# A change to a kernel

A Trainium2 kernel in raw Bass. Each change is traced through the code before it is run; then its result is given, and at the end why.

## The kernel

This version passes the check below. Parts that the changes do not touch are left out, as marked.

~~~python
import concourse.bass as bass
from concourse import mybir
from contextlib import ExitStack
import math
def gnn_kernel(nc, x, src, dst, etype, ew, bases, w_comp, h_bias, W1, b1, out):
    f32, bf16, f16 = mybir.dt.float32, mybir.dt.bfloat16, mybir.dt.float16
    i32, u32, u16 = mybir.dt.int32, mybir.dt.uint32, mybir.dt.uint16
    ALU = mybir.AluOpType
    ACT = mybir.ActivationFunctionType
    AX = mybir.AxisListType
    P = 128
    N, D = x.shape
    E = src.shape[0]
    R, NB = w_comp.shape
    FT = D // P
    NT = -(-N // P)
    XROWS = [min(P, N - P * i) for i in range(NT)]
    EP, EC = 125, E // 125
    assert EP * EC == E
    ECUT = [(0, 112), (112, EP)]
    PAD_DST = float(1 << 20)
    EPS = 1e-5
    HUP = 2.0 ** 11
# ... lines 24 to 50 stand in the diff
    TILE_AT = [r for r in range(NTI) for _ in range(SLOTS[r])]
    C0 = -(-SL // P)
    SLP = C0 * P
    REP = 14
    WMAX = max(WIN)
    UN = 8
    ROW = 2 * D + P
    BQ = 4
    BATCHES = [(s, min(BQ, S0[r] + SLOTS[r] - s), r) for r in range(NTI) for s in range(S0[r], S0[r] + SLOTS[r], BQ)]
# ... lines 60 to 66 stand in the diff
    VEARLY = 3
    SLV = NVAL * VB
    rec_d = nc.dram_tensor("edge_records", [E + P, 4], f32, kind="Internal").ap()
    tab0_d = nc.dram_tensor("rows_layer0", [N, ROW], f16, kind="Internal").ap()
# ... lines 71 to 74 left out
    with ctx:
        def sb(name, shape, dt):
            return ctx.enter_context(nc.sbuf_tensor(name, shape, dt))
        def sem(name):
            return ctx.enter_context(nc.semaphore(name))
# ... lines 80 to 84 left out
        zt = [z.bitcast(f16).rearrange("p (s f b n) -> p s f b n", s=2, f=FT, b=NB) for z in zt_words]
        gath = sb("gath", [P, UN, ROW], f16)
        gath_flat = gath[:, :, :].rearrange("p k d -> p (k d)")
        oh_r = gath_flat.bitcast(bf16).rearrange("p (k d) -> p k d", k=UN)[:, :, 2 * D:ROW]
        room_c = sb("room_c", [P, NT * N // 2], f32)
        C = room_c[:, :].bitcast(f16).rearrange("p (a d) -> p a d", a=NT)
        u_t = sb("u_t", [P, NT, D], f32)
# ... lines 92 to 104 left out
        slots = sb("slots", [1, SLP // WPACK], i32)
        sel = sb("sel", [P, SRING, BQ, NB * WMAX], f32)
        sel_parts = sel[:, :, :, :].rearrange("p r k c -> p (r k c)").bitcast(f16).rearrange(
            "p (r k c n) -> p r k c n", r=SRING, k=BQ, n=2)
# ... lines 109 to 115 stand in the diff
        ident_b = ident[:, :].bitcast(bf16).rearrange("p (c k) -> p c k", k=2)[:, :, 1]
        ones = sb("ones", [P, P], f32)
        ones_b = ones[:, :].bitcast(bf16).rearrange("p (c k) -> p c k", k=2)[:, :, 1]
        part_f = sb("part_f", [P, 1], f32)
        zeros = sb("zeros", [P, 1], f32)
# ... lines 121 to 135 left out
        SC_V, SC_W, SC_U, SC_BASE, NSC = range(5)
# ... lines 137 to 140 left out
        scale, unscale = scale_i[:, :].bitcast(f32), unscale_i[:, :].bitcast(f32)
        unscale_x = sb("unscale_x", [P, 1], f32)
        def carve(words, at=0):
            state = [at]
            def take(dt, n):
                a = state[0]
                state[0] += n if dt in (f32, i32, u32) else -(-n // 2)
                assert state[0] <= words.shape[1], (state[0], words.shape)
                return words[:, a:state[0]].bitcast(dt)
# ... lines 150 to 161 stand in the diff
        part_i = take_z(i32, 1)
        blk_i = take_z(i32, 1)
        ident_fac = take_z(bf16, 2 * P).rearrange("p (s c) -> p s c", s=2)
        blk, wc, wbm = take_z(f32, 1), take_z(f32, NB), take_z(f32, 4)
        wblk = take_z(f32, 4 * NB).rearrange("p (t b) -> p t b", b=NB)
# ... lines 167 to 174 stand in the diff
        take_h = carve(x1_t[:, :, :].rearrange("p k d -> p (k d)"))
        e_src, e_dst, e_typ = (take_h(i32, EC)[0:EP, :] for _ in range(3))
        e_wt = carve(h_t[:, :])(f32, EC)[0:EP, :]
# ... lines 178 to 189 stand in the diff
        rec = rec_w[0:EP, :].rearrange("p (c k) -> p c k", k=4)
        row_f, same, pack_f = rec_w[0:1, 0:SLP], rec_w[0:1, SLP:2 * SLP], rec_w[0:1, 2 * SLP:2 * SLP + SLP // WPACK]
        take_g = carve(gath_flat.bitcast(f32), 5 * ROW // 2)
        win_c, valid, dloc_f, code_f = (take_g(f32, SLV) for _ in range(4))
        have, ok3 = take_g(f32, 1), take_g(f32, 3)
        ok = take_g(f32, 1)
        PS = ctx.enter_context(nc.psum_tensor("PS", [P, 8, D], f32))
        CB, PB, MB, IB = 4, 5, 6, 7
        iota_n = PS[:, IB, 0:P]
        def table_of(i):
# ... lines 200 to 205 stand in the diff
        NM = 3 * NB * FT
# ... lines 207 to 213 stand in the diff
            STEPS[n - SQ_SETUP].append(("sqb", n))
        STEPS[NB - SQ_SETUP].append(("sqw", 0))
        STEPS[SC_AT].append(("largest", 0))
        STEPS[SC_AT + 2].append(("scale", 0))
        for f in range(FT):
            STEPS[WT_AT + f].append(("wt", f))
        for v in range(VEARLY, NVAL):
            STEPS[VB * v - 22].append(("types", v))
# ... lines 222 to 230 stand in the diff
            q = m = 0
            ends = {}
            for s in range(SL):
                r = TILE_AT[s]
                t_g = max(t_g, t_done[s - UN] + 2.0 if s >= UN else 0.0) + GATHER
                t_pe = max(t_pe, t_g + LAND, t_free if s == S0[r] else 0.0) + edge_units(s)
# ... lines 237 to 244 stand in the diff
                until = max(t_g, t_done[s + 1 - UN] + 2.0 if s + 1 >= UN else 0.0) + GATHER + LAND
# ... lines 246 to 252 stand in the diff
                    must = 0 if s == LAST[r] else max(0, -(-(left - RESERVE * stops) // max(1, due - s - stops)))
                    if due - s <= 1:
                        must = left
                    begin = t_pe
                    if m == 0:
                        begin = max(begin, t_ready[q], t_last + 16.0)
# ... lines 259 to 267 left out
                    t_pe = begin + n
# ... lines 269 to 278 left out
            at = SL
# ... lines 280 to 318 left out
        s_ident = sem("s_ident")
# ... lines 320 to 323 left out
        s_ohlt = sem("s_ohlt")
        s_cntmm = sem("s_cntmm")
# ... lines 326 to 356 left out
        s_gathered = [sem(f"s_gathered{k}") for k in range(UN)]
        s_used = sem("s_used")
# ... lines 359 to 364 stand in the diff
        s_cand = sem("s_cand")
        s_cst = sem("s_cst")
        s_own = sem("s_own")
        s_degp = sem("s_degp")
        s_deg = sem("s_deg")
# ... lines 370 to 469 left out
        def _(sp):
# ... lines 471 to 530 left out
            for q in range(NT - 1):
                i = PORDER[q]
                sp.wait_ge(s_uev, q + 1)
                for d, n, p in halves(i):
                    sp.dma_start(u_t[p:p + n, i, :], x1_d[d:d + n, :]).then_inc(s_back[i], 16)
# ... lines 536 to 545 left out
        def _(pool):
# ... lines 547 to 549 left out
            g.memset(past, 0.0).then_inc(s_iota, 1)
            pool.wait_ge(s_iota, 3)
            g.memset(past[:, 1:2], PAD_DST).then_inc(s_rec, 1)
# ... lines 553 to 559 stand in the diff
            last.then_inc(s_iota, 1)
            pool.wait_ge(s_rec_out, 48)
            pool.wait_ge(s_offs, 1)
            for c in range(C0):
                pool.indirect_dma_start(
                    out=padr[:, c, :, :].rearrange("p e k -> p (e k)"), out_offset=None, in_=rec_d[:, :],
                    in_offset=bass.IndirectOffsetOnAxis(ap=offs[:, c:c + 1], axis=0)).then_inc(s_padr, 16)
# ... lines 567 to 569 left out
            with pool.If(any_order > 0):
                with pool.Fori(0, EC) as j:
                    pool.wait_ge(s_any_v, j * 8 + 5)
                    pool.nop(nofuse=True)
                    pool.indirect_dma_start(
                        out=gath[0:EP, 0, :], out_offset=None, in_=tab0_d[:, :],
                        in_offset=bass.IndirectOffsetOnAxis(ap=any_src[:, 0:1], axis=0)).then_inc(s_any_g, 16)
                    pool.indirect_dma_start(
                        out=any_wc[:, :], out_offset=None, in_=w_comp[:, :],
                        in_offset=bass.IndirectOffsetOnAxis(ap=any_typ[:, 0:1], axis=0)).then_inc(s_any_g, 16)
# ... lines 580 to 593 left out
        def _(act):
# ... lines 595 to 600 left out
            for lo, hi in ((0, 112), (112, EP - 1)):
                act.dma_start(e_nxt[lo:hi, :],
                              dst[1 + EC * lo:1 + EC * hi].rearrange("(p c) -> p c", c=EC)).then_inc(s_enxt, 16)
            act.dma_start(e_nxt[EP - 1:EP, 0:EC - 1], dst[1 + (EP - 1) * EC:E].rearrange("(p c) -> p c", p=1)).then_inc(s_enxt, 16)
# ... lines 605 to 608 left out
            a.copy(rec[:, :, 1], e_dst).then_inc(s_rec, 1)
            act.wait_ge(s_edges, 96)
            for k, t in ((0, e_src), (2, e_typ), (3, e_wt)):
                a.copy(rec[:, :, k], t).then_inc(s_rec, 1)
            act.wait_ge(s_rec, 5)
            for lo, hi in ECUT:
                act.dma_start(rec_d[0:E, :].rearrange("(p c) k -> p (c k)", p=EP)[lo:hi, :], rec_w[lo:hi, :]).then_inc(s_rec_out, 16)
            act.dma_start(rec_d[E:E + P, :], past).then_inc(s_rec_out, 16)
# ... lines 617 to 619 left out
            act.wait_ge(s_stat0, 1)
            a.activation(rstd[:, :], mv[:, :, 1], ACT.Sqrt, bias=eps0_t[:, :], scale=HUP ** -2).then_inc(s_sd0, 1)
# ... lines 622 to 627 stand in the diff
                a.activation(x_in[0:r, i, :], x_in[0:r, i, :], ACT.Relu, bias=nmr[0:r, i:i + 1],
                             scale=rstd[0:r, i:i + 1]).then_inc(s_h0, 1)
# ... lines 630 to 632 left out
            def val_hi(v):
                act.wait_ge(s_valf, v + 1)
# ... lines 635 to 640 stand in the diff
                    t, k = base_in[:, n + 2, :, :].rearrange("p f o -> p (f o)"), SQ_BASE + n
                else:
                    act.wait_ge(s_win, 16)
                    t, k = w_in.rearrange("p c i -> p (c i)"), SQ_W
# ... lines 645 to 648 left out
                val_hi(v)
            act.wait_ge(s_sqt[0], 1)
# ... lines 651 to 658 stand in the diff
                    for h in range(2):
                        act.wait_ge(s_any_z, j * 2 + (h + 1))
                        act.nop(nofuse=True)
                        for f in range(FT):
                            a.copy(any_zt[:, f, :, TN * h:TN * (h + 1)], zbank(f)).then_inc(s_any_zc, 1)
                    act.wait_ge(s_any_p, j + 1)
                    act.nop(nofuse=True)
                    a.copy(any_msg, PS[0:EP, PB, :]).then_inc(s_any_msg, 1)
                act.wait_ge(s_any_xi, 1)
                for bank in range(FT):
                    clear(bank, s_any_zero)
                act.wait_ge(s_any_out, 96 * NT)
# ... lines 671 to 694 stand in the diff
                if n >= 2:
                    act.wait_ge(s_blo, n - 1)
                a.activation(base_hl[:, n, 0, :, :], base_in[:, n + 2, :, :], ACT.Copy,
                             scale=scale[:, SC_BASE:SC_BASE + 1]).then_inc(s_bhi, 1)
            def split_w(f):
                act.wait_ge(s_wtr, f + 1)
                a.activation(w1t[:, 0, f, :], PS[:, MB, :], ACT.Copy, scale=scale[:, SC_W:SC_W + 1]).then_inc(s_whi, 1)
            def normalise(q):
# ... lines 703 to 708 left out
                a.activation(h_t[0:r, :], x1_t[0:r, q % 2, :], ACT.Relu, bias=nmr[0:r, q:q + 1],
                             scale=rstd[0:r, q:q + 1]).then_inc(s_h1, 1)
# ... lines 711 to 754 left out
        def _(dve):
            v = nc.vector
            chain = [0]
            def link(ins):
                ins.then_inc(s_link, 1)
                chain[0] += 1
                dve.wait_ge(s_link, chain[0])
# ... lines 762 to 772 left out
            v.tensor_scalar(ident[:, :], iota_f[:, :], part_f[:, :], None, ALU.is_equal).then_inc(s_ident, 1)
            for s in range(2):
                for h in range(2):
                    there = slice(TN * h, TN * (h + 1))
                    v.tensor_scalar(ident_fac[there, s, :], iota_f[there, :], part_f[there, :], 1.0 if s == h else FAC,
# ... lines 778 to 787 stand in the diff
            link(last)
            link(v.tensor_tensor(steps, v3.unsqueeze(2).to_broadcast([P, C0, NTI]),
                                 start_v.unsqueeze(1).to_broadcast([P, C0, NTI]), ALU.is_ge))
            link(v.tensor_tensor(prod, steps, d_base.unsqueeze(1).to_broadcast([P, C0, NTI]), ALU.mult))
# ... lines 792 to 798 left out
                link(v.bn_aggr(mv[0:r, i, :], stats[0:r, :]))
# ... lines 800 to 806 stand in the diff
            link(v.tensor_tensor(prod, steps, d_v.unsqueeze(1).to_broadcast([P, C0, NTI]), ALU.mult))
            link(v.reduce_sum(off_f, prod, AX.X))
            link(v.scalar_tensor_tensor(off_f, v3, float(P), off_f, ALU.mult, ALU.add))
            link(v.tensor_scalar(off_f, off_f, float(E), 0.0, ALU.min, ALU.max))
# ... lines 811 to 817 left out
            v.tensor_reduce(sq[:, SQ_WC:SQ_WC + 1], wc, AX.X, ALU.max, apply_absolute_value=True).then_inc(s_sq0, 1)
# ... lines 819 to 821 left out
            link(v.tensor_scalar(blk_i, part_i, R.bit_length() - 1, None, ALU.logical_shift_right))
            link(v.tensor_copy(blk, blk_i))
# ... lines 824 to 830 stand in the diff
            for c in range(C0):
                v.tensor_scalar(padr[:, c, :, 1], padr[:, c, :, 1], bw_f[:, c:c + 1], None, ALU.subtract).then_inc(s_loc, 1)
            for c in range(C0):
                v.tensor_copy(typ16[:, c, :], padr[:, c, :, 2]).then_inc(s_loc, 1)
            def low(i):
                dve.wait_ge(s_h0hi, i + 1)
                t = table_of(i)
                v.tensor_tensor(t[:, 1, :], x_in[0:XROWS[i], i, :], t[:, 0, :], ALU.subtract).then_inc(s_h0lo, 1)
# ... lines 839 to 974 left out
            with dve.If(any_order > 0):
# ... lines 976 to 982 left out
                with dve.Fori(0, EC) as j:
# ... lines 984 to 994 left out
                    for i in range(NT):
                        for h, t in enumerate(PAIR[i]):
                            there, k = slice(TN * h, TN * (h + 1)), COL[i] // P
                            v.tensor_scalar(any_s[:, i, there], iota_f[0:EP, 0:TN], float(TN * t), any_srcf, ALU.add, ALU.is_equal)
                            last = v.tensor_scalar(any_d[:, k, there], iota_f[0:EP, 0:TN], float(TN * t), any_dstf, ALU.add,
# ... lines 1000 to 1008 left out
                    for i in range(NT):
                        r = ROWS[i]
                        dve.wait_ge(s_any_x, j * NT + (i + 1))
                        v.tensor_tensor(any_x[0:r, i, :], PS[0:r, MB, :], any_x[0:r, i, :], ALU.add).then_inc(s_any_xa, 1)
                    for i in range(NT):
                        dve.wait_ge(s_any_c, j * NT + (i + 1))
                        v.tensor_tensor(any_c[:, i, :], PS[:, 0:3, :].rearrange("p k n -> p (k n)")[:, 0:N], any_c[:, i, :],
                                        ALU.add).then_inc(s_any_ca, 1)
                    dve.wait_ge(s_any_xa, j * NT + NT)
                    dve.wait_ge(s_any_ca, j * NT + NT)
                v.reduce_sum(any_deg, any_c, AX.X).then_inc(s_any_xi, 1)
                dve.wait_ge(s_any_xi, 1)
                v.tensor_copy(deg[:, :], any_deg)
                for i in range(NT):
                    r = ROWS[i]
                    dve.wait_ge(s_any_out, 32 * (2 * i + 1))
                    v.tensor_tensor(any_x[0:r, i, :], x_row[0:r, :], any_x[0:r, i, :], ALU.add).then_inc(s_any_fin, 1)
                for i in range(NT):
# ... lines 1027 to 1029 left out
                    dve.wait_ge(s_any_out, 64 * NT + 32 * i + 16)
                    dve.wait_ge(s_any_fin, NT + 2 * i + 1)
# ... lines 1032 to 1060 stand in the diff
                link(v.tensor_reduce(bound[:, SC_BASE:SC_BASE + 1], sq_all[:, SQ_BASE:SQ_BASE + NB], AX.X, ALU.max))
                v.tensor_copy(bound[:, SC_W:SC_W + 1], sq_all[:, SQ_W:SQ_W + 1])
                link(v.scalar_tensor_tensor(bound[:, SC_U:SC_U + 1], sq_all[:, SQ_W:SQ_W + 1], HH, sq_all[:, SQ_B:SQ_B + 1],
                                            ALU.mult, ALU.add))
                link(v.tensor_scalar(bound[:, SC_U:SC_U + 1], bound[:, SC_U:SC_U + 1], 2.0, None, ALU.mult))
                powers(SC_W, NSC)
                v.tensor_scalar(unscale_x[:, :], unscale[:, SC_V:SC_V + 1], unscale[:, SC_BASE:SC_BASE + 1],
                                1.0 / (HUP * ZDOWN), ALU.mult, ALU.mult).then_inc(s_scaled, 1)
                dve.wait_ge(s_scaled, 1)
            def split_base(n):
                dve.wait_ge(s_bhi, n + 1)
                v.scalar_tensor_tensor(base_hl[:, n, 1, :, :], base_in[:, n + 2, :, :], scale[:, SC_BASE:SC_BASE + 1],
                                       base_hl[:, n, 0, :, :], ALU.mult, ALU.subtract).then_inc(s_blo, 1)
            def split_w(f):
                dve.wait_ge(s_whi, f + 1)
                v.scalar_tensor_tensor(w1t[:, 1, f, :], PS[:, MB, :], scale[:, SC_W:SC_W + 1], w1t[:, 0, f, :],
                                       ALU.mult, ALU.subtract).then_inc(s_wlo, 1)
            def layer1(q):
# ... lines 1079 to 1086 left out
                v.scalar_tensor_tensor(x1, PS[0:r, PB, :], unscale_x[0:r, :], x1, ALU.mult, ALU.add).then_inc(s_x1, 1)
# ... lines 1088 to 1096 left out
            def turned(q):
                r = ROWS[PORDER[q]]
                hi, lo = (hT_t[:, s, :, 0:r] for s in range(2))
                dve.wait_ge(s_hhi, q + 1)
                v.tensor_tensor(lo, PS[:, MB, :].rearrange("p (f n) -> p f n", f=FT)[:, :, 0:r], hi,
                                ALU.subtract).then_inc(s_hlo, 1)
            def add_b(q):
                i = PORDER[q]
                r = ROWS[i]
                dve.wait_ge(s_u, q + 1)
# ... lines 1107 to 1113 stand in the diff
                v.tensor_scalar(dis_up[:, :], deg[:, :], scale[:, SC_U:SC_U + 1], None, ALU.mult)
                v.tensor_scalar(deg_p[:, :], deg[:, :], unscale[:, SC_U:SC_U + 1], None, ALU.mult).then_inc(s_dis, 1)
                dve.wait_ge(s_dis, 1)
            def scaled_u(q):
# ... lines 1118 to 1120 left out
                v.scalar_tensor_tensor(u_part(i, 1)[0:r, :], u_t[0:r, i, :], dis_up[0:r, i:i + 1], u_part(i, 0)[0:r, :],
                                       ALU.mult, ALU.subtract).then_inc(s_uev, 1)
# ... lines 1123 to 1159 left out
            for j in range(NT):
# ... lines 1161 to 1164 left out
                x1 = final(j)[0:r, :]
                v.tensor_tensor(x1, out_tmp(j)[0:r, :], x1, ALU.add).then_inc(s_res, 1)
# ... lines 1167 to 1177 stand in the diff
            def largest(n):
                pe.wait_ge(s_sqd[n], 1)
                mm(PS[:, MB, 0:NSQ], ones[0:NSQ, :], sq_diag[0:NSQ, :], start=True, stop=True).then_inc(s_sqall[n], 1)
            pe.wait_ge(s_sq0, 2)
            columns_of(0)
            pe.wait_ge(s_loc, 2 * C0)
            for c in range(C0):
                mm(PS[0:1, CB, P * c:P * (c + 1)], w_f[:, c:c + 1], ident[:, :], start=True, stop=True)
                last = mm(PS[0:1, PB, P * c:P * (c + 1)], low_f[:, c:c + 1], ident[:, :], start=True, stop=True)
            last.then_inc(s_slotmm, 1)
            for bank, field in ((1, 1), (2, 0), (3, 3)):
                for c in range(C0):
                    last = tr(PS[:, bank, P * c:P * (c + 1)], padr[:, c, :, field], ident[:, :])
                last.then_inc(s_tr, 1)
# ... lines 1192 to 1195 left out
            mm(PS[:, 0, 2:3], ones[0:1, :], same[:, SL:SL + 1], start=True, stop=True).then_inc(s_okmm, 1)
            def types(k):
                shared_free(pe, ("types", k))
                for j in range(VB // 4):
                    for t in range(4):
                        s = VB * k + 4 * j + t
                        last = mm(PS[R * t:R * (t + 1), MB, P * j:P * (j + 1)], ident_b[:, s % P:s % P + 1].to_broadcast([P, R]),
                                  typ16[:, s // P, :], start=True, stop=True)
                last.then_inc(s_types, 1)
            def look(k):
                shared_free(pe, ("look", k))
                for j in range(VB // 4):
                    for s in range(3):
                        last = mm(PS[:, MB, 4 * NB * j:4 * NB * (j + 1)], oh_t[:, k % 2, j, :], wparts[:, s, :],
                                  start=(s == 0), stop=(s == 2))
                last.then_inc(s_look, 1)
            pe.wait_ge(s_wparts, 1)
            for k in range(VEARLY):
                types(k)
                look(k)
# ... lines 1216 to 1222 stand in the diff
                    for h in range(2):
                        pe.wait_ge(s_any_sel, j * 2 + (h + 1))
# ... lines 1225 to 1228 left out
                        for f in range(FT):
                            last = mm(PS[:, f, :], any_h[:, P * f:P * (f + 1)], any_sel.rearrange("p b n -> p (b n)"),
                                      start=True, stop=True)
                        last.then_inc(s_any_z, 1)
                    pe.wait_ge(s_any_zc, j * (2 * FT) + 2 * FT)
                    pe.nop(nofuse=True)
                    for b in range(NB):
                        for f in range(FT):
                            last = mm(PS[0:EP, PB, :], any_zt[:, f, b, 0:EP], base_in[:, b + 2, f, :],
                                      start=(b == f == 0), stop=(b == NB - 1 and f == FT - 1))
                    last.then_inc(s_any_p, 1)
                    pe.wait_ge(s_any_msg, j + 1)
                    pe.nop(nofuse=True)
                    for i in range(NT):
# ... lines 1243 to 1245 left out
                        mm(PS[0:ROWS[i], MB, :], any_d[:, COL[i] // P, 0:ROWS[i]], any_msg, start=True, stop=True).then_inc(s_any_x, 1)
                    for i in range(NT):
# ... lines 1248 to 1250 left out
                        for k in range(3):
                            n = min(D, N - D * k)
                            last = mm(PS[:, k, 0:n], any_s[:, i, :], any_d.rearrange("p a d -> p (a d)")[:, D * k:D * k + n],
                                      start=True, stop=True)
                        last.then_inc(s_any_c, 1)
# ... lines 1256 to 1260 left out
            window = {}
            def slot_windows(s):
                lo = s // WPACK
                k = min(WLOAD, LAST[TILE_AT[s]] // WPACK + 1 - lo)
                words = nc.values_load_multi_w_load_instructions(
                    slots[0:1, lo:lo + k], engines=bass.OrderedEngineSet([pe.engine]), min_val=0,
# ... lines 1267 to 1273 stand in the diff
                here, k = n % SRING, s - BATCHES[n][0]
# ... lines 1275 to 1294 stand in the diff
                        pe.wait_ge(s_x1, q)
                for m in range(lo, hi):
                    b, f, k = m // (3 * FT), m // 3 % FT, m % 3
                    t, u = ((0, 0), (0, 1), (1, 0))[k]
                    last = mm(PS[0:r, PB, :], zt[q % 2][:, t, f, b, 0:r], base_hl[:, b, u, f, :], start=(m == 0), stop=(m == NM - 1))
                if hi == NM:
                    last.then_inc(s_prod, 1)
            def turn(q):
# ... lines 1303 to 1305 left out
                for f in range(FT):
                    last = tr(PS[:, MB, P * f:P * f + r], h_t[0:r, P * f:P * (f + 1)], ident[0:r, 0:r])
                last.then_inc(s_htr, 1)
            def project(q):
# ... lines 1310 to 1314 left out
                for f in range(FT):
                    for s, t in ((0, 0), (0, 1), (1, 0)):
                        last = mm(PS[0:r, MB, :], hT_t[:, s, f, 0:r], w1t[:, t, f, :],
                                  start=(f == s == t == 0), stop=(f == FT - 1 and s == 1))
                last.then_inc(s_u, 1)
            def turn_w(f):
                shared_free(pe, ("wt", f))
                for c in range(FT):
                    last = tr(PS[:, MB, P * c:P * (c + 1)], w_in[:, c, P * f:P * (f + 1)], ident[:, :])
# ... lines 1324 to 1349 left out
            def gcn(j, qs):
# ... lines 1351 to 1359 left out
                def one(q, t, lhs):
                    i = PORDER[q]
                    first = q == t == 0 and lhs is C
                    there = C[0:ROWS[i], i, COL[j]:COL[j] + r] if lhs is C else cext[0:ROWS[i], lhs, i, COL[j]:COL[j] + r]
                    return mm(PS[0:r, FBANK[j], :], there, u_part(i, t)[0:ROWS[i], :], start=first, stop=True,
                              skip_group_check=not first)
# ... lines 1366 to 1371 left out
                with pe.If(any_order > 0):
                    pe.wait_ge(s_cext, 32)
                    for q in qs:
                        for t in range(2):
                            for k in range(2):
# ... lines 1377 to 1384 stand in the diff
                if step is not None:
                    step(NT - 1)
                for _ in range(2 if step is not None else 1):
# ... lines 1388 to 1394 left out
def kernel(**inputs):
# ... lines 1396 to 1401 left out
    for name in _INS:
        a = _np.ascontiguousarray(inputs[name])
        arrays[f"in_{name}_dram"] = a
        args.append(nc.dram_tensor(f"in_{name}_dram", a.shape, _mybir.dt.from_np(a.dtype), kind="ExternalInput").ap())
    shape = inputs["x"].shape
    args.append(nc.dram_tensor("out_0_dram", shape, _mybir.dt.float32, kind="ExternalOutput").ap())
# ... lines 1408 to 1410 left out
~~~

## The check

Each version is built for the chip and then run in the instruction-level simulator with its race detector on. The run must end, and the outputs must be finite and agree with the reference within bounds. A version can fail by a data race, a semaphore race, a deadlock, NaN or inf, wrong values, a read of memory that it has not written, or a refusal by the build. The simulator fills memory that was never written with NaN and refuses most reads of bytes that still belong to an earlier tile.

## Change 1, to the kernel above

~~~diff
--- before.py
+++ after.py
@@ -24,27 +24,34 @@
     ZDOWN = 2.0 ** -27
     FAC = 4096.0
     TN = 64
+    QN = 32
     HA = NT // 2
-    NTI = 2 * NT
-    PORDER = [5, 4, 6, 9, 3, 7, 2, 8, 1, 0]
-    PAIR = [(2 * p, NTI - 1 - 2 * p) for p in range(NT)]
-    PAIR_OF = [t // 2 if t % 2 == 0 else (NTI - 1 - t) // 2 for t in range(NTI)]
-    TORDER = [t for p in PORDER for t in sorted(PAIR[p])]
-    TROWS = [min(TN, N - TN * t) for t in range(NTI)]
-    ROWS = [TN + TROWS[b] for a, b in PAIR]
-    assert all(TROWS[a] == TN for a, b in PAIR)
+    NH = 2 * NT
+    NTI = 2 * NH
+    PORDER = [2, 5, 4, 6, 9, 3, 7, 8, 1, 0]
+    PAIR = [(2 * p, NH - 1 - 2 * p) for p in range(NT)]
+    PAIR_OF = [t // 2 if t % 2 == 0 else (NH - 1 - t) // 2 for t in range(NH)]
+    TORDER = [2 * t + k for p in PORDER for t in sorted(PAIR[p]) for k in range(2)]
+    TROWS = [min(QN, N - QN * t) for t in range(NTI)]
+    HROWS = [min(TN, N - TN * t) for t in range(NH)]
+    ROWS = [TN + HROWS[b] for a, b in PAIR]
+    assert all(HROWS[a] == TN for a, b in PAIR) and min(TROWS) > 0
     COL = [0] * NT
     for n, i in enumerate(sorted(range(NT), key=lambda i: -ROWS[i])):
         COL[i] = P * n
+    def half_col(t):
+        return COL[PAIR_OF[t]] + TN * (t % 2)
+    def place(t):
+        return TN * (t // 2 % 2) + QN * (t % 2)
     def tile_col(t):
-        return COL[PAIR_OF[t]] + TN * (t % 2)
+        return COL[PAIR_OF[t // 2]] + place(t)
     def halves(i):
-        return [(TN * t, TROWS[t], TN * (t % 2)) for t in PAIR[i]]
+        return [(TN * t, HROWS[t], TN * (t % 2)) for t in PAIR[i]]
     def share(i):
-        lo, hi = (math.sqrt(min(TN * k, N) / N) for k in (i, i + 1))
+        lo, hi = (math.sqrt(min(QN * k, N) / N) for k in (i, i + 1))
         return hi - lo
     SLOTS = [-(-int(E * share(i) + 2.0 * math.sqrt(E * share(i) * (1 - share(i)))) // P) for i in TORDER]
-    WIN = [min(TN, 3 + math.ceil(1.2 * P * 2 * math.sqrt(N * min(TN * (i + 1), N)) / E)) for i in TORDER]
+    WIN = [min(TROWS[i], 3 + math.ceil(1.2 * P * 2 * math.sqrt(N * min(QN * (i + 1), N)) / E)) for i in TORDER]
     S0 = [sum(SLOTS[:r]) for r in range(NTI)]
     SL = sum(SLOTS)
     LAST = [S0[r] + SLOTS[r] - 1 for r in range(NTI)]
@@ -60,7 +67,7 @@
     BATCH_AT = [n for n, (s, k, r) in enumerate(BATCHES) for _ in range(k)]
     SRING = 3
     WPACK, WBITS, WLOAD = 4, 6, 6
-    assert TN <= 1 << WBITS
+    assert QN <= 1 << WBITS
     VB = 8
     VN = SLP // VB
     NVAL = -(-SL // VB)
@@ -109,7 +116,7 @@
         oh_ad = sb("oh_ad", [P, SRING, BQ, HA * WMAX], bf16)
         oh_t = sb("oh_t", [P, 2, VB // 4, P], bf16)
         val_f = sb("val_f", [P, 2, VB, NB], f32)
-        c_i = sb("c_i", [P, 2, HA * TN], i32)
+        c_i = sb("c_i", [P, 2, HA * QN], i32)
         wparts = sb("wparts", [P, 3, 4 * NB], bf16)
         rel = sb("rel", [P, 1], f32)
         ident = sb("ident", [P, P], f32)
@@ -150,12 +157,13 @@
             return take
         take_z, take_u, take_c = carve(zt_words[0]), carve(u_t[:, :, :].rearrange("p t d -> p (t d)")), carve(room_c[:, :])
         x_in = take_u(f32, NT * D).rearrange("p (t d) -> p t d", d=D)
-        w_in = u_t[:, 0:FT, :]
+        w_in = u_t[:, 1:FT + 1, :]
+        rest_t = u_t[:, PORDER[-1], :].rearrange("p (f b n) -> p f b n", f=2, b=NB)
+        assert PORDER[-1] == 0
         TZ = 5
         table_z = take_z(f16, TZ * 2 * D).rearrange("p (t s d) -> p t s d", s=2, d=D)
         table_c = take_c(f16, (NT - TZ) * 2 * D).rearrange("p (t s d) -> p t s d", s=2, d=D)
-        oh_lt = take_c(bf16, NTI * EC)[0:EP, :].rearrange("p (r c) -> p r c", c=EC)
-        past = take_c(f32, 4)
+        oh_lt = room_c[0:EP, 0:(NTI - 1) * EC // 2].bitcast(bf16).rearrange("p (r c) -> p r c", c=EC)
         t_i = take_z(i32, EC)[0:EP, :]
         ga = take_z(bf16, EC)[0:EP, :]
         iota_i = take_z(i32, P)
@@ -167,8 +175,6 @@
         take_w = carve(w1t[:, :, :, :].rearrange("p s f o -> p (s f o)").bitcast(f32))
         padr = take_w(f32, C0 * P * 4).rearrange("p (c e k) -> p c e k", c=C0, k=4)
         start_v, base_v, win_v, d_base, d_win, a_v, d_v, cnt_v = (take_w(f32, NTI) for _ in range(8))
-        steps = take_w(f32, C0 * NTI).rearrange("p (c r) -> p c r", c=C0)
-        prod = take_w(f32, C0 * NTI).rearrange("p (c r) -> p c r", c=C0)
         v3, base_p, win_p, off_f, w_f, bw_f, low_f = (take_w(f32, C0) for _ in range(7))
         offs = take_w(u32, C0)
         iota_f = take_w(f32, P)
@@ -178,12 +184,14 @@
         take_h3 = carve(hT_t[:, :, :, :].rearrange("p s f n -> p (s f n)").bitcast(f32))
         e_nxt = take_h3(i32, EC)[0:EP, :]
         viol_s = take_h3(f32, 1)[0:EP, :]
+        past = take_h3(f32, 4)
         b_row = sel[:, :, :, :].rearrange("p r k c -> p (r k c)")[0:1, 0:D]
         squares = val[:, :, :].rearrange("p t b -> p (t b)")
         junk = squares[:, SLV * NB - FT * D // 2:].bitcast(bf16)
         take_v = carve(squares[:, 0:SLV * NB - FT * D // 2], VEARLY * VB * NB)
         side_f, tile_f = take_v(f32, SLV), take_v(f32, SLV)
         tile_s = take_v(u32, SLV)
+        steps, prod = (take_v(f32, C0 * NTI).rearrange("p (c r) -> p c r", c=C0) for _ in range(2))
         take_g = carve(gath_flat.bitcast(f32))
         viol = take_g(f32, EC)[0:EP, :]
         rec_w = take_g(f32, EC * 4)
@@ -200,6 +208,8 @@
             return table_z[0:XROWS[i], i, :, :] if i < TZ else table_c[0:XROWS[i], i - TZ, :, :]
         def zbank(f):
             return PS[:, f, :].rearrange("p (b n) -> p b n", n=TN)
+        sums = PS[:, 0:FT, :].rearrange("p f (u b n) -> p f u b n", u=2, n=QN)
+        tile_counts = PS[:, CB, 0:HA * QN].rearrange("p (a n) -> p a n", n=QN)
         NV = 20
         STEPS = [[] for _ in range(SL + NV)]
         PROD = [[] for _ in range(SL + NV)]
@@ -207,7 +217,8 @@
         SQ_SETUP, SC_AT, BS_AT, WT_AT = 3, 11, 15, 38
         for r in range(NTI):
             STEPS[LAST[r]].append(("flush", r))
-            STEPS[LAST[r] + (3 if r + 1 < NTI else 1)].append(("own", r))
+            if r % 2:
+                STEPS[LAST[r] + (3 if r + 1 < NTI else 1)].append(("own", r // 2))
         for n in range(NB):
             STEPS[BS_AT + 5 * n // 2].append(("bsplit", n))
         for n in range(SQ_SETUP, NB):
@@ -222,9 +233,9 @@
             STEPS[VB * v - 19].append(("look", v))
         STEPS[SL + 1].append(("deg", 0))
         def place_products():
-            GATHER, LAND, FREE, READY, RESERVE, FIRST = 5.8, 12.0, 26.0, 15.0, 26, 34
+            GATHER, LAND, FREE, READY, RESERVE, FIRST = 5.8, 12.0, 20.0, 12.0, 22, 34
             def edge_units(s):
-                return 12 * (NB * WIN[TILE_AT[s]] / D + 0.02) + 0.4
+                return 3.6
             t_pe = t_g = 0.0
             t_done, t_free, t_ready, t_last = [], 0.0, {}, 0.0
             extra = [0.0] * (SL + NV)
@@ -237,8 +248,8 @@
                 t_done.append(t_pe)
                 if s == LAST[r]:
                     t_free = t_pe + FREE
-                    if r % 2:
-                        t_ready[r // 2] = t_pe + READY
+                    if r % 4 == 3:
+                        t_ready[r // 4] = t_pe + READY
                 t_pe += extra[s]
                 if s + 1 == SL:
                     break
@@ -246,7 +257,7 @@
                 if s == LAST[r]:
                     until = max(until, t_free)
                 while q < NT - 1 and q in t_ready and (q or s >= FIRST):
-                    due = LAST[2 * q + 4] if q + 2 < NT else SL
+                    due = LAST[4 * q + 8] if q + 2 < NT else SL
                     stops = sum(s < x < due for x in LAST)
                     left = NM - m
                     have = left + NM * sum(k in t_ready for k in range(q + 1, NT - 1))
@@ -359,6 +370,7 @@
         s_mask = sem("s_mask")
         s_sel = sem("s_sel")
         s_hi = sem("s_hi")
+        s_rest = sem("s_rest")
         s_lo = sem("s_lo")
         s_zero = sem("s_zero")
         s_ci = sem("s_ci")
@@ -553,7 +565,7 @@
             for r, i in enumerate(TORDER):
                 before = TORDER[r - 1] if r else None
                 g.memset(start_v[:, r:r + 1], float(S0[r]))
-                g.memset(d_base[:, r:r + 1], float(TN * i - (TN * before if r else 0)))
+                g.memset(d_base[:, r:r + 1], float(QN * i - (QN * before if r else 0)))
                 g.memset(d_win[:, r:r + 1], float(WIN[r] - (WIN[r - 1] if r else 0)))
             for r in range(NTI):
                 last = g.memset(win_c[:, S0[r]:S0[r] + SLOTS[r] if r + 1 < NTI else SLV], float(WIN[r]))
@@ -622,6 +634,8 @@
             act.wait_ge(s_nmr0, 1)
             def high(i):
                 act.wait_ge(s_h0, i + 1)
+                if i == TZ:
+                    act.wait_ge(s_cntmm, 1)
                 a.copy(table_of(i)[:, 0, :], x_in[0:XROWS[i], i, :]).then_inc(s_h0hi, 1)
             for i in range(NT):
                 r = XROWS[i]
@@ -635,6 +649,10 @@
                 a.copy(val_parts[:, VB * v:VB * (v + 1), :, 1], val_f[:, v % 2, :, :]).then_inc(s_valhi, 1)
             def clear(bank, done):
                 a.copy(PS[:, bank, :], zeros[:, 0:1].to_broadcast([P, D])).then_inc(done, 1)
+            def clear_banks(lo, hi):
+                a.copy(PS[:, lo:hi, :].rearrange("p f d -> p (f d)"), zeros[:, 0:1].to_broadcast([P, (hi - lo) * D])).then_inc(s_zero, 1)
+            def clear_counts():
+                a.copy(PS[:, CB, 0:HA * QN], zeros[:, 0:1].to_broadcast([P, HA * QN])).then_inc(s_zero, 1)
             def squares_of(n):
                 if n < NB:
                     act.wait_ge(s_bin[n], 16)
@@ -651,8 +669,9 @@
             for n in range(SQ_SETUP):
                 squares_of(n)
             act.wait_ge(s_flag, 1)
-            for bank in range(FT + 1):
-                clear(bank, s_zero)
+            clear_banks(0, 2)
+            clear_banks(2, FT)
+            clear_counts()
             any_order = act.value_load(flag[0:1, 0:1], min_val=0, max_val=1)
             with act.If(any_order > 0):
                 with act.Fori(0, EC) as j:
@@ -671,24 +690,25 @@
             act.wait_ge(s_tab0, 16 * (NT + 3))
             act.dma_start(w_in, W1.rearrange("(c p) i -> p c i", p=P)).then_inc(s_win, 16)
             def flush(r):
-                i, q, h = TORDER[r], r // 2, TORDER[r] % 2
-                n, at = TROWS[i], tile_col(i)
-                if r % 2 == 0 and q >= 2:
+                i, q = TORDER[r], r // 4
+                n, at, to = TROWS[i], tile_col(i), place(i)
+                if r % 4 == 0 and q >= 2:
                     act.wait_ge(s_prod, q - 1)
-                if r == 2:
+                if r == 4:
                     act.wait_ge(s_blo, NB)
                 act.wait_ge(s_used, LAST[r] + 1)
-                for f in range(FT):
-                    a.activation(zt[q % 2][:, 0, f, :, TN * h:TN * (h + 1)], zbank(f), ACT.Copy, scale=ZDOWN).then_inc(s_hi, 1)
-                for f in range(FT):
-                    act.wait_ge(s_lo, FT * r + f + 1)
-                    clear(f, s_zero)
+                for h in range(2):
+                    for f in (2 * h, 2 * h + 1):
+                        a.activation(zt[q % 2][:, 0, f, :, to:to + QN], sums[:, f, 1, :, :], ACT.Copy, scale=ZDOWN).then_inc(s_hi, 1)
+                for h in range(2):
+                    act.wait_ge(s_lo, FT * r + 2 * h + 2)
+                    clear_banks(2 * h, 2 * h + 2)
                 act.wait_ge(s_ci, r + 1)
-                clear(CB, s_zero)
+                clear_counts()
                 act.wait_ge(s_cand, r + 1)
                 for k in range(2):
                     a.copy(C[:, HA * k:HA * (k + 1), at:at + n],
-                           c_i[:, k, :].rearrange("p (a d) -> p a d", d=TN)[:, :, 0:n]).then_inc(s_cst, 1)
+                           c_i[:, k, :].rearrange("p (a d) -> p a d", d=QN)[:, :, 0:n]).then_inc(s_cst, 1)
             def split_base(n):
                 if n == 0:
                     act.wait_ge(s_scaled, 1)
@@ -778,10 +798,11 @@
                                     ALU.is_equal, ALU.mult).then_inc(s_ident_fac, 1)
             v.tensor_scalar(iota_n, iota_f[:, :], 1.0, None, ALU.add)
             dve.wait_ge(s_edst, 32)
-            link(v.tensor_scalar(t_i, e_dst, TN.bit_length() - 1, None, ALU.logical_shift_right))
+            link(v.tensor_scalar(t_i, e_dst, QN.bit_length() - 1, None, ALU.logical_shift_right))
             link(v.tensor_copy(ga, t_i))
-            for r, i in enumerate(TORDER):
-                v.tensor_scalar(oh_lt[:, r, :], ga, float(i), None, ALU.is_lt).then_inc(s_ohlt, 1)
+            for k, i in enumerate(i for i in TORDER if i):
+                v.tensor_scalar(oh_lt[:, k, :], ga, float(i), None, ALU.is_lt).then_inc(s_ohlt, 1)
+            v.memset(cnt_v, 0.0)
             dve.wait_ge(s_iota, 4)
             for c in range(C0):
                 last = v.tensor_scalar(v3[:, c:c + 1], part_f[:, :], float(P * c), None, ALU.add)
@@ -800,7 +821,13 @@
             moments0(0)
             moments0(1)
             dve.wait_ge(s_cntmm, 1)
-            link(v.reduce_sum(cnt_v, PS[:, 0, 0:NTI * 20].rearrange("p (r c) -> p r c", c=20), AX.X))
+            first = TORDER.index(0)
+            for lo, hi in ((0, min(first, 20)), (min(first, 20), first), (first, max(first, 20)), (max(first, 20), NTI - 1)):
+                if lo < hi:
+                    to = lo + (lo >= first)
+                    there = PS[:, lo // 20, 20 * (lo % 20):20 * (lo % 20 + hi - lo)].rearrange("p (r c) -> p r c", c=20)
+                    last = v.reduce_sum(cnt_v[:, to:to + hi - lo], there, AX.X)
+            link(last)
             link(v.scalar_tensor_tensor(a_v, start_v, -float(P), cnt_v, ALU.mult, ALU.add))
             v.tensor_copy(d_v[:, 0:1], a_v[:, 0:1])
             link(v.tensor_tensor(d_v[:, 1:NTI], a_v[:, 1:NTI], a_v[:, 0:NTI - 1], ALU.subtract))
@@ -824,7 +851,7 @@
             dve.wait_ge(s_padr, 16 * C0)
             v.tensor_copy(low_f, padr[:, :, 0, 1])
             link(v.tensor_tensor(w_f, padr[:, :, 0, 1], base_p, ALU.subtract))
-            link(v.tensor_scalar(bw_f, win_p, -1.0, float(TN), ALU.mult, ALU.add))
+            link(v.tensor_scalar(bw_f, win_p, -1.0, float(QN), ALU.mult, ALU.add))
             link(v.tensor_tensor(w_f, w_f, bw_f, ALU.min))
             link(v.tensor_scalar(w_f, w_f, 0.0, None, ALU.max))
             link(v.tensor_tensor(bw_f, base_p, w_f, ALU.add))
@@ -1032,29 +1059,39 @@
                     v.tensor_tensor(any_stage, any_c[:, i, :], any_stage, ALU.subtract).then_inc(s_any_fin, 1)
                 dve.wait_ge(s_any_out, 96 * NT)
             def flush(r):
-                i, q, h = TORDER[r], r // 2, TORDER[r] % 2
-                for f in range(FT):
-                    hi, lo = (zt[q % 2][:, s, f, :, TN * h:TN * (h + 1)] for s in range(2))
-                    dve.wait_ge(s_hi, FT * r + f + 1)
-                    v.scalar_tensor_tensor(lo, zbank(f), ZDOWN, hi, ALU.mult, ALU.subtract).then_inc(s_lo, 1)
+                i, q = TORDER[r], r // 4
+                to = place(i)
+                for h in range(2):
+                    hi, lo = (zt[q % 2][:, s, 2 * h:2 * h + 2, :, to:to + QN] for s in range(2))
+                    cross, main = (sums[:, 2 * h:2 * h + 2, u, :, :] for u in range(2))
+                    for f in range(2):
+                        dve.wait_ge(s_hi, FT * r + 2 * h + f + 1)
+                        if r or h:
+                            dve.wait_ge(s_lo, FT * r + 2 * h + f - 1)
+                        v.scalar_tensor_tensor(rest_t[:, f, :, :], main[:, f, :, :], ZDOWN, hi[:, f, :, :], ALU.mult,
+                                               ALU.subtract).then_inc(s_rest, 1)
+                    for f in range(2):
+                        dve.wait_ge(s_rest, FT * r + 2 * h + f + 1)
+                        v.scalar_tensor_tensor(lo[:, f, :, :], cross[:, f, :, :], ZDOWN, rest_t[:, f, :, :], ALU.mult,
+                                               ALU.add).then_inc(s_lo, 1)
                 if r:
                     dve.wait_ge(s_cst, 2 * r)
-                v.tensor_copy(c_i[:, 0, :], PS[:, CB, 0:HA * TN]).then_inc(s_ci, 1)
+                v.tensor_copy(c_i[:, 0, :], PS[:, CB, 0:HA * QN]).then_inc(s_ci, 1)
                 dve.wait_ge(s_ci, r + 1)
                 v.tensor_scalar(c_i[:, 1, :], c_i[:, 0, :], int(FAC).bit_length() - 1, None, ALU.logical_shift_right)
                 v.tensor_scalar(c_i[:, 0, :], c_i[:, 0, :], int(FAC) - 1, None, ALU.bitwise_and).then_inc(s_cand, 1)
-            def own(r):
-                i = TORDER[r]
-                n, col = TROWS[i], tile_col(i)
-                dve.wait_ge(s_cst, 2 * r + 2)
+            def own(k):
+                i = TORDER[2 * k] // 2
+                n, col = HROWS[i], half_col(i)
+                dve.wait_ge(s_cst, 4 * k + 4)
                 mine = C[:, PAIR_OF[i], col:col + n]
                 at = TN * (i % 2)
                 v.tensor_tensor(mine, mine, ident[:, at:at + n], ALU.add).then_inc(s_own, 1)
-                dve.wait_ge(s_own, r + 1)
-                if r:
-                    dve.wait_ge(s_deg, r)
+                dve.wait_ge(s_own, k + 1)
+                if k:
+                    dve.wait_ge(s_deg, k)
                 v.reduce_sum(deg_p[:, :], C[:, :, col:col + n], AX.X).then_inc(s_degp, 1)
-                dve.wait_ge(s_degp, r + 1)
+                dve.wait_ge(s_degp, k + 1)
                 v.tensor_tensor(deg[:, :], deg[:, :], deg_p[:, :], ALU.add).then_inc(s_deg, 1)
             def scales():
                 columns_read(1)
@@ -1107,7 +1144,7 @@
                 v.scalar_tensor_tensor(u_t[0:r, i, :], PS[0:r, MB, :], unscale[0:r, SC_W:SC_W + 1], b1_t[0:r, :],
                                        ALU.mult, ALU.add).then_inc(s_ub, 1)
             def degrees():
-                dve.wait_ge(s_deg, NTI)
+                dve.wait_ge(s_deg, NH)
                 v.tensor_scalar(deg[:, :], deg[:, :], 1.0, None, ALU.max).then_inc(s_degsum, 1)
                 dve.wait_ge(s_sqrt, 1)
                 link(v.reciprocal(deg[:, :], deg_p[:, :]))
@@ -1167,11 +1204,12 @@
         @block.tensor
         def _(pe):
             mm, tr = nc.tensor.matmul, nc.tensor.transpose
-            pe.wait_ge(s_ohlt, NTI)
-            pe.wait_ge(s_ident, 1)
+            pe.wait_ge(s_ohlt, NTI - 1)
             for j in range(EC // 20):
-                last = mm(PS[:, 0, 0:NTI * 20], ones_b[0:EP, :], oh_lt[:, :, 20 * j:20 * (j + 1)], start=(j == 0),
-                          stop=(j == EC // 20 - 1))
+                for bank, lo in enumerate(range(0, NTI - 1, 20)):
+                    hi = min(NTI - 1, lo + 20)
+                    last = mm(PS[:, bank, 0:(hi - lo) * 20], ones_b[0:EP, :], oh_lt[:, lo:hi, 20 * j:20 * (j + 1)],
+                              start=(j == 0), stop=(j == EC // 20 - 1))
             last.then_inc(s_cntmm, 1)
             def columns_of(n):
                 tr(PS[0:NSQ, MB, 0:P], sq[:, :], ident[:, :]).then_inc(s_sqt[n], 1)
@@ -1216,7 +1254,7 @@
             pe.wait_ge(s_flag, 1)
             any_order = pe.value_load(flag[0:1, 0:1], min_val=0, max_val=1)
             with pe.If(any_order > 0):
-                pe.wait_ge(s_zero, FT + 1)
+                pe.wait_ge(s_zero, 3)
                 for n in range(NB):
                     pe.wait_ge(s_bin[n], 16)
                 with pe.Fori(0, EC) as j:
@@ -1267,7 +1305,7 @@
                     max_val=(1 << WPACK * WBITS) - 1, skip_runtime_bounds_check_because="a word of WPACK begins")[1]
                 for n in range(WPACK * lo, min(WPACK * (lo + k), SL)):
                     begin = words[n // WPACK - lo] // (1 << WBITS * (n % WPACK)) % (1 << WBITS)
-                    window[n] = begin.with_bounds(min_val=0, max_val=TN - WIN[TILE_AT[n]])
+                    window[n] = begin.with_bounds(min_val=0, max_val=max(0, QN - WIN[TILE_AT[n]]))
             def edges(s, at):
                 r = TILE_AT[s]
                 n, w = BATCH_AT[s], WIN[r]
@@ -1275,20 +1313,22 @@
                 pe.wait_ge(s_gathered[s % UN], 16 * (s // UN + 1))
                 if k == 0:
                     pe.wait_ge(s_sel, n + 1)
+                for f in range(FT):
+                    if s == S0[r] and f % 2 == 0:
+                        pe.wait_ge(s_zero, 3 * r + f // 2 + 1)
+                    there = sums[:, f, :, :, bass.ds(at, w)]
+                    mm(there, gath[:, s % UN, P * f:P * (f + 1)],
+                       sel_parts[:, here, k, 0:NB * w, :].rearrange("p c u -> p u c"), start=False, stop=True, skip_group_check=True)
+                    mm(there[:, 0, :, :], gath[:, s % UN, D + P * f:D + P * (f + 1)], sel_parts[:, here, k, 0:NB * w, 1],
+                       start=False, stop=True, skip_group_check=True)
                 if s == S0[r]:
-                    pe.wait_ge(s_zero, (FT + 1) * (r + 1))
-                for f in range(FT):
-                    there = zbank(f)[:, :, bass.ds(at, w)]
-                    for t, u in ((0, 1), (0, 0), (1, 1)):
-                        mm(there, gath[:, s % UN, D * t + P * f:D * t + P * (f + 1)], sel_parts[:, here, k, 0:NB * w, u],
-                           start=False, stop=True, skip_group_check=True)
-                there = PS[:, CB, 0:HA * TN].rearrange("p (a n) -> p a n", n=TN)[:, :, bass.ds(at, w)]
-                mm(there, oh_r[:, s % UN, :], oh_ad[:, here, k, 0:HA * w], start=False, stop=True,
+                    pe.wait_ge(s_zero, 3 * r + 3)
+                mm(tile_counts[:, :, bass.ds(at, w)], oh_r[:, s % UN, :], oh_ad[:, here, k, 0:HA * w], start=False, stop=True,
                    skip_group_check=True).then_inc(s_used, 1)
             def product(q, lo, hi):
                 r = ROWS[PORDER[q]]
                 if lo == 0:
-                    pe.wait_ge(s_lo, FT * (2 * q + 2))
+                    pe.wait_ge(s_lo, FT * (4 * q + 4))
                     if q == 0:
                         pe.wait_ge(s_blo, NB)
                     else:
@@ -1377,8 +1417,8 @@
                                 one(q, t, k)
                 if qs[-1] == NT - 1:
                     one(NT - 1, 1, C).then_inc(s_fin, 1)
-            pe.wait_ge(s_zero, (FT + 1) * (NTI + 1))
-            pe.wait_ge(s_own, NTI)
+            pe.wait_ge(s_zero, 3 * (NTI + 1))
+            pe.wait_ge(s_own, NH)
             early = list(range(NT - 1))
             begun = 0
             for step in (turn, project, None):
~~~

### Trace

1. The hunks in order.
 - Geometry: `QN = 32`, `NH = 2 * NT`, `NTI = 2 * NH`, new `PORDER`, `place`, `half_col`; slots and windows per 32 rows.
 - `assert QN <= 1 << WBITS`; `c_i` shrinks to `HA * QN`.
 - `w_in` becomes `u_t[:, 1:FT + 1, :]`, `rest_t` takes `u_t[:, 0]`, and `oh_lt` moves to the start of `room_c`, over `table_c`.
 - `steps`, `prod` move from `w1t` to `squares`; `past` moves to `hT_t`.
 - New PSUM views `sums`, `tile_counts`; `own` runs once per half; the product placement model is rescaled.
 - New semaphore `s_rest`; Pool memsets use `QN`.
 - ACT: `high` waits `s_cntmm`; `clear_banks`, `clear_counts`; new `flush`.
 - DVE: 39 `oh_lt` rows, `cnt_v` memset, split reductions, new `flush`, `own`, `degrees`.
 - PE: `s_ident` wait removed, counting in two banks, merged edge matmuls, new thresholds.

2. Sizes. `PORDER` has ten entries, so NT = 10, NH = 20, NTI = 40. A 2 KiB bank gives D = 512, FT = 4; `zbank` with n = 64 gives NB = 8. `min(TROWS) > 0` needs N > 1248. N and E are not printed. N = 1250 and E = 40000 (EC = 320) fit the layout, since skipping one tile in `oh_lt` gives 39·320/2 = 6240 words against 10·1250/2 = 6250. Those values serve below as a working assumption.

3. Carve asserts. By formula the 40 tiles give SL near 350, so C0 = 3 and SLV near 352. `take_w`: 1536 + 8·40 + 21 + 3 + 128 = 2008 of 2048 words. `take_v`: 192 + 3·352 + 2·120 = 1488, limit 8·352 − 1024 = 1792. `take_h3`: 320 + 1 + 4 of 512. With E near 30000 SLV would be near 272 and `take_v` would need 1248 of 1152, so the fit rests on E; the skipped tile points to the larger E.

4. Does `table_c` overwrite `oh_lt` too early? `oh_lt` is read only by the counting matmuls, whose last one increments `s_cntmm`. ACT's first `table_c` write is `high(5)`, behind `if i == TZ: act.wait_ge(s_cntmm, 1)`. DVE's `low(i)` waits `s_h0hi, i + 1`, hence is behind ACT. PE needs only `s_ohlt` 39, which DVE emits with no wait on `high`, so no cycle.

5. Removed `pe.wait_ge(s_ident, 1)`. `ident` is written on DVE before every `oh_lt` instruction, and PE waits for all 39. The kernel relies on this elsewhere: `low_f` carries no increment and reaches PE only through later `s_loc` increments of the same queue. PSUM accesses and `ident` readers come later still. The writer of `ones` is in left-out lines.

6. Counting. Banks 0 and 1 take 400 and 380 columns, each with its own `start` at j = 0. `TORDER.index(0)` is 36 (pair 0 is last: tiles 0, 1, 38, 39). The reductions cover (0,20), (20,36), (36,39), the last going to `cnt_v` 37..39 from bank 1 columns 320..380. Entry 36 stays at the memset zero, and no destination lies below tile 0. PE next writes bank 1 in the `tr` loop after `s_loc`, which DVE increments after these reads.

7. `steps` and `prod` at words 1248..1488 of `squares`. `junk` starts at 1792 and the early values end at 192. The first later `val` writes there are ACT's, after `s_valf`, which comes from DVE; the visible uses of `prod` precede the value pipeline on DVE. The remaining lines are left out.

8. `u_t`. `w_in` covers 1..4, and `PORDER[0] = 2` now means `add_b(0)` writes `u_t[2]`. That follows `s_u` of `project(0)`, which multiplies `w1t`, built from `w_in`'s transposes; the largest-value step precedes the scale used there. `rest_t` is `u_t[0]`, pair 0's slot, at q = 9: `sp` reloads only q < 9, and `add_b(9)` comes behind DVE's wait for `s_u` 10, which PE raises only after its own wait for `s_lo` 160. The x rows there are already consumed: ACT waited `s_tab0` before any flush.

9. Edge matmuls. Old terms: hi·lo, hi·hi, lo·hi. New: one matmul writes u = 0 (hi·sel low) and u = 1 (hi·sel high) through `"p c u -> p u c"`; the second adds lo·sel high to `there[:, 0]`. So cross = u 0 and main = u 1, as `flush` names them. Output is 2·8·13 = 208 columns at most, in one bank; the steps of u (256) and b (32) are regular. `start=False` on zeroed data gives the same sum whether the written bit is set or clear, as the Trainium skill's PSUM page says.

10. `flush` semaphores, r = 0. ACT makes four `s_hi`. DVE waits 1, 2 for banks 0, 1, emits rest 1, 2, then waits `s_rest` 1, 2 and emits `s_lo` 1, 2. ACT waits `s_lo` 2 and clears banks 0–1 (`s_zero` 4). For h = 1, `rest_t[0]` waits `s_lo` 0+2+0−1 = 1, its earlier reader. At r = 1, h = 0, f = 0 the wait is 3, the lo of r 0, h 1, f 0. At r = 39 the last `s_lo` is 160, and `product(9)` waits 16·9+16 = 160.

11. Bank conflicts. The Trainium skill makes any two engines on one bank and quadrant an error. DVE touches bank f after its `s_hi`; ACT is then on another bank and returns only after both lo's. PE waits `3 * r + f // 2 + 1`: r = 1 gives 4 for banks 0–1, 5 for 2–3, 6 for CB. CB is cleared after `s_ci`. Total 3 + 120 = 123 = 3·41. The fallback's `s_zero` 3 also matches.

12. Legality. ACT writes fp32 across two PSUM banks, 1024 elements, inside the stated 4K limit. Each DVE instruction has one PSUM input; `rest_t` and `hi` start on partition 0.

13. `own` and C. `own(k)` waits `s_cst` 4k+4, both quarter tiles. Tile 39 has `tile_col` 1152 + 64 + 32 = 1248 and two columns, ending at 1250. `own` increments 20 times; PE and `degrees` wait NH. `c_i` reuse waits `s_cst` 2r.

14. Schedule. Slots of r 0..4 are about 10, 9, 5, 5, 7, so `LAST[4]` is 35. The last `bsplit` is at 15 + 17 = 32, so ACT's `s_blo` wait at r = 4 follows it in both queues. `s_prod, q - 1` at r = 4q pairs with `due = LAST[4 * q + 8]`; the largest index is 36. Tile 39's single slot is the last, so no later flush is crowded.

15. Windows. `bw_f` clamps at QN − WIN; for tile 39 that is 30 with width 2, ending at 32. Edges of a next tile fall at or beyond the window width. Overfull slots would reach the flagged fallback.

16. Weighing. No step ends in a fault. The riskiest new access is `oh_lt` under `table_c`, closed by `act.wait_ge(s_cntmm, 1)`; next is `rest_t` reuse, closed by the `s_lo` wait. What remains open is the carve fit, which rests on E, and the left-out selection lines. The forecast is that the version will pass.

Verdict before the run: it passes the check (chance of passing: 77 in 100).

### Result

The version passed the check. It also gave the right result on a Trainium2 chip.

## Why change 1 passed

A near version deadlocked:

~~~text
DeadlockException: Deadlock detected!
simulate(): machine quiescent with 5 timeline(s) still parked — deadlock:
  Core 0: ACT waits for DVE, DVE waits for ACT.
  The program has branches, so an instruction said to be still to come may never run.
  Core 0: ACT is stuck at I-2235 (EventSemaphore, just before kernel.py:702): s_blo (Sem193) is 7 and must be >= 8. DVE I-3825 (TensorScalarPtr, kernel.py:1109) would add 1, but comes 15 instructions after I-3800, where DVE is stuck.
[cut]
~~~

From that version to this one:

~~~diff
--- before.py
+++ after.py
@@ -29,5 +29,5 @@
     NH = 2 * NT
     NTI = 2 * NH
-    PORDER = [5, 4, 6, 9, 3, 7, 2, 8, 1, 0]
+    PORDER = [2, 5, 4, 6, 9, 3, 7, 8, 1, 0]
     PAIR = [(2 * p, NH - 1 - 2 * p) for p in range(NT)]
     PAIR_OF = [t // 2 if t % 2 == 0 else (NH - 1 - t) // 2 for t in range(NH)]
~~~

The place that could most easily have broken is ACT's wait in `flush`: `if r == 4:` `act.wait_ge(s_blo, NB)`. Both queues take work from `STEPS`, so the eighth `bsplit` must come before flush 4. It sits at step 15 + 5·7//2 = 32.

With `PORDER = [2, 5, 4, ...]` the run opens with tiles 8, 9, 30, 31, then 18. On the inferred N = 1250 and E = 40000 their slots are 10, 9, 5, 5 and 7, so `LAST[4]` is 35, three steps after that split.

The near version opens with `[5, 4, ...]`: tiles 18 to 21, then 16, with 7, 7, 6, 6 and 7 slots. `LAST[4]` is then 32, a tie. `STEPS[LAST[r]].append(("flush", r))` runs in the loop before the `bsplit` appends, so flush goes first in the list of step 32.

The message fits: ACT waits with `s_blo` at 7, needing 8, and DVE's I-3825, which would add the eighth, comes 15 instructions after I-3800. DVE is likely parked in its own flush 4 on `s_hi`, which ACT would raise only after its wait.

The rule comes from code and message: an in-order queue cannot pass a wait whose increment lies behind that wait's own dependents. The order of `PORDER` keeps this right.

The trace in hindsight. The forecast was right. Step 14 decided it: its slots, `LAST[4]` of 35 and last `bsplit` at 32 recount exactly, though it did not mention how thin the three-step margin is. Step 16 ranked `oh_lt` under `table_c` and the `rest_t` reuse as riskiest, while the near version broke at step 14's place.



Steps 2, 3 and 14 rest on the inferred N and E; the near message agrees with those sizes, since they give the tie at 32. Steps 5, 7, 15 and 16 lean partly on left-out lines. The pass settles the carve fit for the check's inputs, and the chip run gave the right result too.

To carry over. When tiles are split or reordered in a step table shared by several in-order queues, recompute the step of each flush that waits on setup work, and check that the setup is listed earlier, ties included, by the order of the appends.
